# A change to a kernel

A Trainium2 kernel in raw Bass. Each change is traced through the code before it is run; then its result is given, and at the end why.

## The inputs

From the reference program:

~~~python
kernel_name = 'mk_vit_tower_cls_d1_tok_img768_r4_b27b77'
~~~

The reference program's inputs, by name, type and shape:

~~~text
x: float32 [64, 3, 224, 224]
cls_tok: float32 [1, 1, 192]
L0_tok_W_proj: float32 [192, 768]
L0_tok_b_proj: float32 [192]
L0_attn_wq: float32 [4, 192, 192]
L0_attn_wk: float32 [4, 192, 192]
L0_attn_wv: float32 [4, 192, 192]
L0_attn_wo: float32 [4, 192, 192]
L0_attn_w_gate: float32 [192, 768]
L0_attn_w_up: float32 [192, 768]
L0_ffn_gate_w: float32 [192, 4]
L0_ffn_gate_b: float32 [4]
L0_ffn_gate_center: float32 [4]
L0_ffn_w1: float32 [4, 192, 768]
L0_ffn_b1: float32 [4, 768]
L0_ffn_w2: float32 [4, 768, 192]
L0_ffn_b2: float32 [4, 192]
~~~

## The kernel

This version passes the check below. Parts that the changes do not touch are left out, as marked.

~~~python
from contextlib import ExitStack
import concourse.bass as bass
from concourse import mybir
F32 = mybir.dt.float32
F16 = mybir.dt.float16
ALU = mybir.AluOpType
ACT = mybir.ActivationFunctionType
AX_X = mybir.AxisListType.X
IMGS = 64
PAIR = 2
STEPS = IMGS // PAIR
TOK = 197
TP = PAIR * TOK
D = 192
KB = 96
DB = D // KB
PATCH = 768
PKT = PATCH // 128
E = 4
HD = 16
G = E * D // KB
HG = KB // HD
HU = HG // 2
HP = HG // 2
KS, QS = 3, 2
VW = 2 * HD + 1
WIN = 64
HID = 768
HM = HID // 128
ROWS = (128, TOK - 128)
QW = (0, 128)
KW0 = (0, TOK - 2 * 69)
KWN = (128, 138)
UNITS = G * 8
WSCALE = 256.0
INV = 1.0 / WSCALE
# ... lines 37 to 40 left out
def tile_of(tt):
    half, img = tt // 2, tt % 2
    return half, img, TOK * img + 128 * half, ROWS[half]
def unit_of(u):
    return u // 8, u // 4 % 2, u // 2 % 2, u % 2
def twos_of(g):
    return [(0, 3, 3 * (g // 3), g % 3)] if g < 6 else [(0, 2, 6, g - 6), (2, 1, g, 2)]
def vit_layer(nc, x_t, wp, tok_bias, wqkv, wo, wgu, gate_w, gate_bc, w1, b1, w2, b2, ident, mask_id,
              masks, out):
    with ExitStack() as ctx:
        def sb(name, shape, dt=F32):
            return ctx.enter_context(nc.sbuf_tensor(name, shape, dt))
        def sem(name):
            return ctx.enter_context(nc.semaphore(name))
        wp_s = sb("wp_s", [128, 2, PKT, D], F16)
        wqkv_s = sb("wqkv_s", [128, 2, 3, 2, E * D], F16)
        wgu_s = sb("wgu_s", [128, 2, 2 * E, 2 * D], F16)
        w1_s = sb("w1_s", [128, 2, 2, E, HID], F16)
        w2_s = sb("w2_s", [128, 2, E, HM, D], F16)
        gate_s = sb("gate_s", [128, 2, 2, E], F16)
        b2_s = sb("b2_s", [E, 2, D], F16)
        b1_s = sb("b1_s", [128, E, HM])
        tok_bias_s = sb("tok_bias_s", [128, 2, D])
# ... lines 64 to 68 left out
        x_s = sb("x_s", [128, 2, PKT, TP], F16)
        h_next = sb("h_next", [128, 4, D])
        h = sb("h", [128, 4, D])
        z = sb("z", [128, 4, 256])
        zt1 = sb("zt1", [128, 3, TP], F16)
        zt2 = sb("zt2", [128, 3, TP], F16)
# ... lines 75 to 79 left out
        qt_f, kt_f = sb("qt_f", [128, 2 * G * TP], F16), sb("kt_f", [128, 2 * G * TP], F16)
# ... lines 81 to 84 left out
        ot = qt_f[:].rearrange("p (e c t) -> p e c t", e=E, c=4)
# ... lines 86 to 88 left out
        XR, PR = 4, 3
        p_s = sb("p_s", [128, XR * HU * KWN[1]])
        sig = p_s[:, 0:4 * D].rearrange("p (t d) -> p t d", t=4)
        gated = p_s[:, 4 * D:8 * D].rearrange("p (t d) -> p t d", t=4)
        smin = sb("smin", [128, XR, HU])
        pt = sb("pt", [128, PR, 2, HU * KWN[1]], F16)
# ... lines 95 to 102 left out
        GR = 3
        gel = sb("gel", [128, GR, TP])
        ht_f = sb("ht_f", [128, 2 * HM * TP], F16)
        ht = ht_f[:].rearrange("p (s m t) -> p s m t", s=2, m=HM)
        x_raw = ht_f[:].bitcast(F32).rearrange("p (k t) -> p k t", k=PKT)
        acc = sb("acc", [128, 4, D])
        bank = [ctx.enter_context(nc.psum_tensor(f"bank{n}", [128, 512], F32)) for n in range(8)]
        const_in = sem("const_in")
        stage_in = sem("stage_in")
        x_in = sem("x_in")
        y_out = sem("y_out")
# ... lines 114 to 120 stand in the diff
            x_hi x_lo""".split()
        S = {n: sem(n) for n in names}
        nums = sorted(s.num for s in S.values())
        assert nums == list(range(nums[0], nums[0] + len(nums)))
# ... lines 125 to 146 left out
        ]
        D_PASSES = ((0, 0, 0), (0, 0, 1), (1, 0, 0), (0, 1, 2), (1, 1, 2))
        def product(psum, passes):
# ... lines 150 to 160 stand in the diff
                if ready:
                    pe.wait_ge(S[ready], tt + 1)
                for blk in range(2):
                    mm = nc.tensor.transpose(bank[b0 + blk][:, c0:c0 + rows],
                                             z[0:rows, tt, 128 * blk:128 * blk + 128], ident_s[0:rows, 0:rows])
            mm.then_inc(S[done], 1)
        def high_of(act, b0, target, done, his):
            act.wait_ge(S[done], 1)
            for blk in range(2):
                nc.scalar.copy(target[:, 2 * blk, :], bank[b0 + blk][:, 0:TP]).then_inc(S[his], 1)
        def low_of(dve, b0, target, his, los):
            dve.wait_ge(S[his], 1)
            nc.vector.tensor_tensor(target[:, 1, :], bank[b0][:, 0:TP], target[:, 0, :],
                                    ALU.subtract).then_inc(S[los], 1)
            dve.wait_ge(S[his], 2)
            nc.vector.tensor_tensor(target[64:128, 2, :], bank[b0 + 1][64:128, 0:TP], target[64:128, 2, :],
                                    ALU.subtract).then_inc(S[los], 1)
        class Chain:
            def __init__(self, dve):
                self.dve, self.n = dve, 0
            def __call__(self, ins):
                self.n += 1
                ins.then_inc(S["dve_own"], 1)
                self.dve.wait_ge(S["dve_own"], self.n)
        def moments(chain, src, tt):
            half, img, _, rows = tile_of(tt)
            chain(nc.vector.bn_stats(stats[0:rows, tt, :], src[0:rows, tt, :]))
            chain(nc.vector.bn_aggr(mv[0:rows, tt, :], stats[0:rows, tt, :]))
            if img == 1:
                nc.vector.tensor_scalar(veps[0:rows, 2 * half:2 * half + 2], mv[0:rows, tt - 1:tt + 1, 1],
                                        LN_EPS, None, ALU.add).then_inc(S["var_ready"], 1)
        def inverse_std(pool, times):
            for half in range(2):
                t0, rows = 2 * half, ROWS[half]
                pool.wait_ge(S["var_ready"], 2 * times + half + 1)
                nc.gpsimd.tensor_tensor(rstd[0:rows, t0:t0 + 2], veps[0:rows, t0:t0 + 2],
                                        power[0:rows, t0:t0 + 2], ALU.pow).then_inc(S["rstd_ready"], 1)
        def normalise(dve, times, src, z, ready, tt):
            half, _, _, rows = tile_of(tt)
            dve.wait_ge(S["rstd_ready"], 2 * times + half + 1)
            for z0, z_n, s0 in ((0, D, 0), (D, 64, 128)):
                ins = nc.vector.tensor_scalar(z[0:rows, tt, z0:z0 + z_n], src[0:rows, tt, s0:s0 + z_n],
# ... lines 203 to 218 stand in the diff
                mm = product(bank[6][0:rows, E * tt:E * tt + E],
                             [(zt2[:, zi, c0:c0 + rows], gate_s[:, s, blk, :]) for s, blk, zi in D_PASSES])
            mm.then_inc(S["lg_mm"], 1)
        def choose(dve, chain):
            dve.wait_ge(S["lg_mm"], 1)
            for half in range(2):
                rows, t0 = ROWS[half], 2 * half
# ... lines 226 to 239 left out
                nc.vector.tensor_scalar(onehot_inv[0:rows, t0:t0 + 2, :], oh, INV, None,
                                        ALU.mult).then_inc(S["onehot_ready"], 1)
        def turn_onehot(pe):
# ... lines 243 to 247 left out
            mm.then_inc(S["oht_mm"], 1)
        def copy_onehot(dve):
            dve.wait_ge(S["oht_mm"], 1)
            nc.vector.tensor_copy(oht[:], bank[7][0:E, 0:TP]).then_inc(S["oht_ready"], 1)
        def bias2(pe):
            pe.wait_ge(S["oht_ready"], 1)
            for tt in range(4):
                half, img, c0, rows = tile_of(tt)
                mm = product(bank[6 + half][0:rows, D * img:D * img + D],
                             [(oht[:, c0:c0 + rows], b2_s[:, s, :]) for s in range(2)])
                if img == 1:
                    mm.then_inc(S["b2_mm"], 1)
        def add_bias2(dve):
# ... lines 261 to 310 stand in the diff
            for tt in range(4):
                half, img, _, rows = tile_of(tt)
                sp.wait_ge(S["acc_ready"], 2 + 4 * (E - 1) + tt + 1)
                sp.dma_start(out[pair, img, 128 * half:128 * half + rows, :],
                             acc[0:rows, tt, :]).then_inc(y_out, 16)
        with nc.Block() as block:
            @block.sync
            def _(sp):
                sp.dma_start(x_raw, x_t[0]).then_inc(x_in, 16)
                consts = [(ident_s, ident), (mask_id_s, mask_id), (masks_s, masks),
                          (tok_bias_s, tok_bias), (b1_s, b1)]
                sp.dma_start(gate_bc_s[:], gate_bc).then_inc(y_out, 16)
                sp.dma_start(wo_raw, wo).then_inc(const_in, 16)
                sp.dma_start(wgu_raw, wgu).then_inc(const_in, 16)
                for n, (stage, c0, cols, rows, src, _, _, free) in enumerate(splits):
                    if free:
                        sp.wait_ge(split_lo, free)
                    sp.dma_start(stage[0:rows, c0:c0 + cols], src).then_inc(stage_in, 16)
                    sp.wait_ge(stage_in, 16 * (n + 1))
                for dst, src in consts:
                    sp.dma_start(dst[:], src).then_inc(const_in, 16)
                sp.wait_ge(const_in, 16 * (2 + len(consts)))
            @block.scalar
            def _(act):
                for n, (stage, c0, cols, rows, _, target, scale, _) in enumerate(splits):
                    act.wait_ge(stage_in, 16 * (n + 1))
                    nc.scalar.activation(target(0), stage[0:rows, c0:c0 + cols], ACT.Copy,
                                         scale=scale).then_inc(split_hi, 1)
                for g in range(2 * E):
                    act.wait_ge(merge_mm, g + 1)
                    nc.scalar.activation(wgu_s[:, 0, g, :], bank[g][:, 0:2 * D], ACT.Copy,
                                         scale=WSCALE).then_inc(split_hi, 1)
                act.wait_ge(x_in, 16)
                nc.scalar.copy(x_s[:, 0], x_raw).then_inc(split_hi, 1)
            @block.vector
            def _(dve):
                for n, (stage, c0, cols, rows, _, target, scale, _) in enumerate(splits):
                    dve.wait_ge(split_hi, n + 1)
                    nc.vector.scalar_tensor_tensor(out=target(1), in0=stage[0:rows, c0:c0 + cols],
                                                   scalar=scale, in1=target(0), op0=ALU.mult,
                                                   op1=ALU.subtract).then_inc(split_lo, 1)
                for g in range(2 * E):
                    dve.wait_ge(split_hi, len(splits) + g + 1)
                    nc.vector.scalar_tensor_tensor(out=wgu_s[:, 1, g, :], in0=bank[g][:, 0:2 * D],
                                                   scalar=WSCALE, in1=wgu_s[:, 0, g, :], op0=ALU.mult,
                                                   op1=ALU.subtract).then_inc(split_lo, 1)
                dve.wait_ge(split_hi, len(splits) + 2 * E + 1)
                nc.vector.tensor_tensor(x_s[:, 1], x_raw, x_s[:, 0], ALU.subtract).then_inc(split_lo, 1)
                dve.wait_ge(split_lo, 4)
                nc.vector.memset(v[:, :, :, :, 2 * HD:VW], 1.0)
                nc.vector.memset(power[:], -0.5)
                for e in range(E):
                    nc.vector.memset(rank_s[:, e:e + 1], float(E - e))
            @block.tensor
            def _(pe):
                pe.wait_ge(const_in, 16 * 2)
                for g in range(2 * E):
                    e, i0 = g // 2, g % 2 * 128
                    for k in range(DB):
                        mm = nc.tensor.matmul(bank[g][:, 0:2 * D], wo_raw[:, k, e, i0:i0 + 128],
                                              wgu_raw[:, e * DB + k, :], start=(k == 0), stop=(k == DB - 1))
                    mm.then_inc(merge_mm, 1)
        with nc.Block() as block:
            @block.sync
            def _(sp):
# ... lines 376 to 383 stand in the diff
                high_of(act, 4, zt1, "z1t_mm", "z1t_hi")
            @block.gpsimd
            def _(pool):
                inverse_std(pool, 0)
# ... lines 388 to 403 stand in the diff
                return bank[n % PB][0:ROWS[j // 4], 0:2 * D]
            return bank[n % PB][0:KB, 0:TP]
        def proj_target(n, part):
            kind, j = proj[n]
            if kind == "v":
                half, img, _, rows = tile_of(j // 2)
                return v[0:rows, img, 2 * half, 24 * (j % 2):24 * (j % 2) + 24, part * HD:part * HD + HD]
            return (kt if kind == "k" else qt)[:, j, part, :]
        def proj_src(n):
            p = proj_psum(n)
            return p.rearrange("p (h d) -> p h d", d=HD) if proj[n][0] == "v" else p
        def proj_scale(n):
# ... lines 416 to 423 stand in the diff
        def split_heads(ap):
            return ap.rearrange("p (h k) -> p h k", h=HU)
        def shift_on_dve(u):
# ... lines 427 to 443 stand in the diff
            with nc.Block(no_gpsimd_drain=True) as block:
                @block.sync
                def _(sp):
                    def stack(g):
                        sp.wait_ge(S["proj_lo"], len(proj) if g >= 3 else 2 * 3)
# ... lines 449 to 471 left out
                def _(pe):
                    turn(pe, z, None, 6, "z2t_mm")
                    for n, (kind, j) in enumerate(proj):
# ... lines 475 to 481 left out
                        if n >= PB:
                            pe.wait_ge(S["proj_lo"], n - PB + 1)
                        if kind == "v":
                            _, _, c0, rows = tile_of(j // 2)
                            w0 = 2 * D * (j % 2)
                            passes = [(zt1[:, zi, c0:c0 + rows], wqkv_s[:, s, 2, blk, w0:w0 + 2 * D])
                                      for s, blk, zi in D_PASSES]
                        else:
                            m = 0 if kind == "q" else 1
                            passes = [(wqkv_s[:, s, m, blk, KB * j:KB * j + KB], zt1[:, zi, :])
                                      for s, blk, zi in D_PASSES]
                        product(proj_psum(n), passes).then_inc(S["proj_mm"], 1)
                    def scores(u):
                        g, half, hh, img = unit_of(u)
                        q0, rows = TOK * img + QW[half], ROWS[half]
                        k0, kn = TOK * img + KW0[half], KWN[half]
                        if u % 8 == 0:
# ... lines 499 to 504 stand in the diff
                                         start=True, stop=False)
                        for two, j0, j1 in ((0, 0, 2), (1, 2, 3)) if hh == 0 else ((1, 0, 1), (2, 1, 3)):
                            h0 = HU * hh
                            mm = nc.tensor.matmul(ps[:, j0 * kn:j1 * kn], qst[:, g % QS, two, q0:q0 + rows],
                                                  kst[:, g % KS, h0 + j0:h0 + j1, k0:k0 + kn],
                                                  start=False, stop=(j1 == HU))
                        mm.then_inc(S["scores_mm"], 1)
                    def turn_p(u):
                        _, half, _, _ = unit_of(u)
                        rows, kn, nk = ROWS[half], KWN[half], (128, 69)[half]
# ... lines 515 to 522 stand in the diff
                    def times_v(u):
                        g, half, hh, img = unit_of(u)
# ... lines 525 to 530 stand in the diff
                            pe.wait_ge(S["o_copied"], w)
                        for j in range(HU):
                            head = HG * g + HU * hh + j
                            passes = []
                            for b in range(1 + half):
                                c = ((1 + half) * j + b) * nk
                                passes += [(pt[0:nk, u % PR, s, c:c + rows], v[0:nk, img, half + b, head, :])
                                           for s in range(2)]
                            mm = product(o_bank(rows)[:, img, HU * hh + j, :], passes)
# ... lines 540 to 591 stand in the diff
                        nc.scalar.activation(proj_target(n, 0), proj_src(n), ACT.Copy,
                                             scale=proj_scale(n)).then_inc(S["proj_hi"], 1)
                        if n == PB:
                            act.wait_ge(x_in, 16 * i + 32)
                            nc.scalar.copy(x_s[:, 0], x_raw).then_inc(S["x_hi"], 1)
                    for s in range(PIPE):
                        w = window_at(s, LAG_OC)
                        if w is not None:
# ... lines 600 to 603 left out
                            nc.scalar.copy(o_raw[0:rows, w % 2], o_bank(rows)).then_inc(S["o_copied"], 1)
                        u = s - LAG_T
                        if 0 <= u < UNITS:
                            half = unit_of(u)[1]
                            nk, n = (128, 69)[half], HU * KWN[half]
# ... lines 609 to 615 stand in the diff
                            rows, kn = ROWS[half], KWN[half]
                            if shift_on_dve(s):
                                act.wait_ge(S["shifted"], 1 + sum(shift_on_dve(j) for j in range(s)))
                                ins = nc.scalar.activation(p_slot(s), p_slot(s), ACT.Exp, scale=-1.0)
                            else:
                                act.wait_ge(S["min_ready"], s + 1)
                                if s >= XR:
                                    act.wait_ge(S["pt_mm"], s - XR + 1)
                                for j in range(HU):
                                    ins = nc.scalar.activation(
# ... lines 626 to 647 stand in the diff
                        half, g = w % 2, w // 2
                        e, gp, rows = g // 2, g % 2, ROWS[half]
                        o = o_e[0:rows, e % 2, 2 * half:2 * half + 2]
# ... lines 651 to 654 left out
                        nc.gpsimd.tensor_tensor(mine, o_raw[0:rows, w % 2, :, :, 0:HD],
                                                o_raw[0:rows, w % 2, :, :, HD:2 * HD],
                                                ALU.add).then_inc(S["o_summed"], 1)
# ... lines 658 to 660 left out
                        if gp == 1:
                            twice = o[:, :, D:256].rearrange("p t (h d) -> p t h d", d=HD)
                            nc.gpsimd.tensor_tensor(twice, mine[:, :, 2:HG], rcp[:, :, 2:HG].broadcast_to(
                                [rows, PAIR, HG - 2, HD]), ALU.mult).then_inc(S["o_twice"], 1)
                            pool.wait_ge(S["o_twice"], 2 * e + half + 1)
                        nc.gpsimd.tensor_tensor(mine, mine, rcp.broadcast_to([rows, PAIR, HG, HD]),
# ... lines 667 to 679 stand in the diff
                    low_of(dve, 6, zt2, "z2t_hi", "z2t_lo")
                    for n in range(len(proj)):
                        dve.wait_ge(S["proj_hi"], n + 1)
                        nc.vector.scalar_tensor_tensor(out=proj_target(n, 1), in0=proj_src(n),
                                                       scalar=proj_scale(n), in1=proj_target(n, 0),
                                                       op0=ALU.mult, op1=ALU.subtract).then_inc(S["proj_lo"], 1)
                        if n == AT_CHOOSE:
                            choose(dve, chain)
# ... lines 688 to 693 stand in the diff
                        if s < UNITS:
                            half = unit_of(s)[1]
                            rows, kn = ROWS[half], KWN[half]
                            ps = split_heads(bank[s % 2][0:rows, 0:HU * kn])
# ... lines 698 to 700 left out
                            if shift_on_dve(s):
# ... lines 702 to 704 left out
                                nc.vector.tensor_tensor(split_heads(p_slot(s)), ps,
                                                        least.unsqueeze(2).broadcast_to([rows, HU, kn]),
                                                        ALU.subtract).then_inc(S["shifted"], 1)
                        u = s - LAG_T
                        if 0 <= u < UNITS:
# ... lines 710 to 716 stand in the diff
                        if w is not None:
                            rows = ROWS[w % 2]
                            dve.wait_ge(S["o_copied"], w + 1)
                            if w >= 2:
# ... lines 721 to 760 stand in the diff
            def _(sp):
                store(sp, STEPS - 1)
                sp.wait_ge(y_out, 64 * STEPS + 80)
            @block.tensor
            def _(pe):
                turn(pe, z, None, 6, "z2t_mm")
                pe.wait_ge(S["z2t_lo"], 2)
# ... lines 768 to 794 stand in the diff
    import numpy as np
    f = np.float32
    def rows(a, kb):
# ... lines 798 to 811 left out
        for two, n, j0, row in twos_of(g):
# ... lines 813 to 818 left out
    for half in range(2):
# ... lines 820 to 853 left out
~~~

## The check

Each version is built for the chip and then run in the instruction-level simulator with its race detector on. The run must end, and the outputs must be finite and agree with the reference within bounds. A version can fail by a data race, a semaphore race, a deadlock, NaN or inf, wrong values, a read of memory that it has not written, or a refusal by the build. The simulator fills memory that was never written with NaN and refuses most reads of bytes that still belong to an earlier tile.

## Change 1, to the kernel above

~~~diff
--- before.py
+++ after.py
@@ -114,7 +114,7 @@
         split_hi = sem("split_hi")
         split_lo = sem("split_lo")
         merge_mm = sem("merge_mm")
-        names = """patch_mm z1_ready z2_ready z1t_mm z1t_hi z1t_lo z2t_mm z2t_hi z2t_lo var_ready rstd_ready
+        names = """patch_mm embedded z1_ready z2_ready z1t_mm z1t_hi z1t_lo z2t_mm z2t_hi z2t_lo var_ready rstd_ready
             proj_mm proj_hi proj_lo v_dup stacked0 stacked1 stacked2 scores_mm min_ready shifted p_ready pt_mm pt_hi pt_lo pv_mm
             o_copied o_summed o_rcp_ready o_twice o_ready ot_mm ot_hi ot_lo gu_mm sig_ready dve_own h_moved
             lg_mm onehot_ready oht_mm oht_ready b2_mm acc_ready hid_mm gel_ready ht_hi ht_lo ffn_mm
@@ -150,11 +150,21 @@
             for n, (stat, mov) in enumerate(passes):
                 mm = nc.tensor.matmul(psum, stat, mov, start=(n == 0), stop=(n == len(passes) - 1))
             return mm
-        def patch_tile(tt):
+        PATCH_BANK, PATCH_PARTS = 2, 3
+        def patch_psum(tt):
+            return bank[PATCH_BANK][0:tile_of(tt)[3], D * (tt % 2):D * (tt % 2) + D]
+        def patch_part(pe, n):
+            tt, part = divmod(n, PATCH_PARTS)
             _, _, c0, rows = tile_of(tt)
-            product(bank[tt][0:rows, 0:D], [(x_s[:, s, k, c0:c0 + rows], wp_s[:, m, k, :])
-                                            for k in range(PKT) for s, m in ((0, 0), (0, 1), (1, 0))]
-                    ).then_inc(S["patch_mm"], 1)
+            if part == 0 and tt == 2:
+                pe.wait_ge(S["embedded"], 1)
+            passes = [(x_s[:, s, k, c0:c0 + rows], wp_s[:, m, k, :])
+                      for k in range(PKT) for s, m in ((0, 0), (0, 1), (1, 0))]
+            size = len(passes) // PATCH_PARTS
+            for p in range(size * part, size * part + size):
+                mm = nc.tensor.matmul(patch_psum(tt), *passes[p], start=(p == 0), stop=(p == len(passes) - 1))
+            if part == PATCH_PARTS - 1:
+                mm.then_inc(S["patch_mm"], 1)
         def turn(pe, z, ready, b0, done):
             for tt in range(4):
                 _, _, c0, rows = tile_of(tt)
@@ -203,16 +213,12 @@
                                               mv[0:rows, tt, 0:1], rstd[0:rows, tt:tt + 1], ALU.subtract,
                                               ALU.mult)
             ins.then_inc(S[ready], 1)
-        def embed(dve, chain):
-            for tt in range(4):
-                half, _, _, rows = tile_of(tt)
-                dve.wait_ge(S["patch_mm"], tt + 1)
-                chain(nc.vector.scalar_tensor_tensor(out=h_next[0:rows, tt, :], in0=bank[tt][0:rows, 0:D],
-                                                     scalar=INV, in1=tok_bias_s[0:rows, half, :],
-                                                     op0=ALU.mult, op1=ALU.add))
-                moments(chain, h_next, tt)
-            for tt in range(4):
-                normalise(dve, 0, h_next, z, "z1_ready", tt)
+        def add_token_bias(half):
+            rows, t0 = ROWS[half], 2 * half
+            return nc.vector.scalar_tensor_tensor(
+                out=h_next[0:rows, t0:t0 + 2, :],
+                in0=bank[PATCH_BANK][0:rows, 0:2 * D].rearrange("p (t d) -> p t d", t=2), scalar=INV,
+                in1=tok_bias_s[0:rows, half:half + 1, :].broadcast_to([rows, 2, D]), op0=ALU.mult, op1=ALU.add)
         def logits():
             for tt in range(4):
                 _, _, c0, rows = tile_of(tt)
@@ -261,50 +267,69 @@
             for half in range(2):
                 rows, t0 = ROWS[half], 2 * half
                 dve.wait_ge(S["b2_mm"], half + 1)
-                nc.vector.tensor_tensor(acc[0:rows, t0:t0 + 2, :], acc[0:rows, t0:t0 + 2, :],
+                nc.vector.tensor_tensor(acc[0:rows, t0:t0 + 2, :], h[0:rows, t0:t0 + 2, :],
                                         bank[6 + half][0:rows, 0:2 * D].rearrange("p (t d) -> p t d", t=2),
                                         ALU.add).then_inc(S["acc_ready"], 1)
-        def hidden_mm(pe, e):
-            for m in range(HM):
-                a = HM * e + m
-                if a >= 2:
-                    pe.wait_ge(S["gel_ready"], a - 1)
-                product(bank[5 + a % 2][:, 0:TP], [(w1_s[:, s, blk, e, 128 * m:128 * m + 128], zt2[:, zi, :])
-                                                   for s, blk, zi in D_PASSES]).then_inc(S["hid_mm"], 1)
-        def hidden_act(act, e):
-            for m in range(HM):
-                a = HM * e + m
-                act.wait_ge(S["hid_mm"], a + 1)
-                if a >= GR:
-                    act.wait_ge(S["ht_lo"], a - GR + 1)
-                nc.scalar.activation(gel[:, a % GR, :], bank[5 + a % 2][:, 0:TP], ACT.Gelu,
-                                     bias=b1_s[:, e, m:m + 1], scale=INV).then_inc(S["gel_ready"], 1)
-        def hidden_split(dve, e, in_loop):
-            for m in range(HM):
-                a = HM * e + m
-                dve.wait_ge(S["gel_ready"], a + 1)
-                if m == 0 and e == 0 and in_loop:
-                    dve.wait_ge(S["x_lo"], 1)
-                if m == 0 and e >= 1:
-                    dve.wait_ge(S["ffn_mm"], 4 * e)
-                nc.vector.tensor_copy(ht[:, 0, m, :], gel[:, a % GR, :]).then_inc(S["ht_hi"], 1)
-                dve.wait_ge(S["ht_hi"], a + 1)
-                nc.vector.tensor_tensor(ht[:, 1, m, :], gel[:, a % GR, :], ht[:, 0, m, :],
-                                        ALU.subtract).then_inc(S["ht_lo"], 1)
+        HID_BANK, OUT_BANK, EARLY = 6, 4, 2
+        def hidden_mm(pe, a):
+            e, m = divmod(a, HM)
+            if a >= 2:
+                pe.wait_ge(S["gel_ready"], a - 1)
+            product(bank[HID_BANK + a % 2][:, 0:TP],
+                    [(w1_s[:, s, blk, e, 128 * m:128 * m + 128], zt2[:, zi, :]) for s, blk, zi in D_PASSES]
+                    ).then_inc(S["hid_mm"], 1)
         def expert_mm(pe, b):
             e, tt = b // 4, b % 4
             _, _, c0, rows = tile_of(tt)
             pe.wait_ge(S["ht_lo"], HM * (e + 1))
-            pe.wait_ge(S["acc_ready"], 2 + b)
-            product(bank[7][0:rows, 0:D], [(ht[:, s, m, c0:c0 + rows], w2_s[:, w, e, m, :])
-                                           for m in range(HM) for s, w in ((0, 0), (0, 1), (1, 0))]
+            pe.wait_ge(S["acc_ready"], 2 + max(b - 1, 0))
+            product(bank[OUT_BANK + b % 2][0:rows, 0:D], [(ht[:, s, m, c0:c0 + rows], w2_s[:, w, e, m, :])
+                                                          for m in range(HM) for s, w in ((0, 0), (0, 1), (1, 0))]
                     ).then_inc(S["ffn_mm"], 1)
+        def experts_pe(pe):
+            for m in range(HM):
+                hidden_mm(pe, m)
+            for e in range(E):
+                if e + 1 < E:
+                    for m in range(EARLY):
+                        hidden_mm(pe, HM * (e + 1) + m)
+                for tt in range(4):
+                    expert_mm(pe, 4 * e + tt)
+                if e + 1 < E:
+                    for m in range(EARLY, HM):
+                        hidden_mm(pe, HM * (e + 1) + m)
+        def gelu(act, a):
+            e, m = divmod(a, HM)
+            act.wait_ge(S["hid_mm"], a + 1)
+            if a >= GR:
+                act.wait_ge(S["ht_lo"], a - GR + 1)
+            nc.scalar.activation(gel[:, a % GR, :], bank[HID_BANK + a % 2][:, 0:TP], ACT.Gelu,
+                                 bias=b1_s[:, e, m:m + 1], scale=INV).then_inc(S["gel_ready"], 1)
+        def hidden_high(act, a):
+            act.wait_ge(S["gel_ready"], a + 1)
+            nc.scalar.copy(ht[:, 0, a % HM, :], gel[:, a % GR, :]).then_inc(S["ht_hi"], 1)
+        def experts_act(act):
+            for e in range(E):
+                for m in range(EARLY):
+                    gelu(act, HM * e + m)
+                if e >= 1:
+                    act.wait_ge(S["ffn_mm"], 4 * e)
+                for m in range(EARLY):
+                    hidden_high(act, HM * e + m)
+                for m in range(EARLY, HM):
+                    gelu(act, HM * e + m)
+                    hidden_high(act, HM * e + m)
+        def hidden_low(pool, e):
+            for a in range(HM * e, HM * e + HM):
+                pool.wait_ge(S["ht_hi"], a + 1)
+                nc.gpsimd.tensor_tensor(ht[:, 1, a % HM, :], gel[:, a % GR, :], ht[:, 0, a % HM, :],
+                                        ALU.subtract).then_inc(S["ht_lo"], 1)
         def add_expert(dve, b):
             e, tt = b // 4, b % 4
             rows = tile_of(tt)[3]
             dve.wait_ge(S["ffn_mm"], b + 1)
             dve.wait_ge(S["acc_ready"], 2 + b)
-            nc.vector.scalar_tensor_tensor(out=acc[0:rows, tt, :], in0=bank[7][0:rows, 0:D],
+            nc.vector.scalar_tensor_tensor(out=acc[0:rows, tt, :], in0=bank[OUT_BANK + b % 2][0:rows, 0:D],
                                            scalar=onehot_inv[0:rows, tt, e:e + 1], in1=acc[0:rows, tt, :],
                                            op0=ALU.mult, op1=ALU.add).then_inc(S["acc_ready"], 1)
         def store(sp, pair):
@@ -376,8 +401,8 @@
                 sp.dma_start(x_raw, x_t[1]).then_inc(x_in, 16)
             @block.tensor
             def _(pe):
-                for tt in range(4):
-                    patch_tile(tt)
+                for n in range(4 * PATCH_PARTS):
+                    patch_part(pe, n)
                 turn(pe, z, "z1_ready", 4, "z1t_mm")
             @block.scalar
             def _(act):
@@ -388,16 +413,26 @@
             @block.vector
             def _(dve):
                 nc.vector.memset(kst, 0.0)
-                embed(dve, Chain(dve))
+                chain = Chain(dve)
+                for half in range(2):
+                    dve.wait_ge(S["patch_mm"], 2 * half + 2)
+                    add_token_bias(half).then_inc(S["embedded"], 1)
+                    dve.wait_ge(S["embedded"], half + 1)
+                    for img in range(PAIR):
+                        moments(chain, h_next, 2 * half + img)
+                for tt in range(4):
+                    normalise(dve, 0, h_next, z, "z1_ready", tt)
                 low_of(dve, 4, zt1, "z1t_hi", "z1t_lo")
                 dve.wait_ge(S["z1t_mm"], 1)
                 nc.vector.memset(z[:], 0.0)
-                nc.vector.memset(acc[:], 0.0)
+                nc.vector.memset(h[:], 0.0)
         nc.all_engine_barrier(sems_to_clear=per_turn)
         qk = [(kind, j) for j in range(G) for kind in ("k", "q")]
         proj = qk[:6] + [("v", n) for n in range(8)] + qk[6:]
         v_first, PB = 6, 6
         AT_LOGITS, AT_CHOOSE, AT_ONEHOT, AT_BIAS2, AT_ADD2 = 4, 6, 12, 16, 19
+        def last_use(b):
+            return max(n for n in range(len(proj)) if n % PB == b) + 1
         def proj_psum(n):
             kind, j = proj[n]
             if kind == "v":
@@ -416,8 +451,10 @@
             return -INV * HD ** -0.5 if proj[n][0] == "q" else INV
         def stacks_done(g):
             return sum(16 * 9 * len(twos_of(n)) for n in range(g % 3, g + 1, 3))
+        T_BANK, O_BANK, OT_BANK = 3, 5, 6
+        GU_BANKS = (2, 0, 1, 3)
         def o_bank(rows):
-            return bank[4][0:rows, 0:PAIR * HG * VW].rearrange("p (i h c) -> p i h c", i=PAIR, h=HG)
+            return bank[O_BANK][0:rows, 0:PAIR * HG * VW].rearrange("p (i h c) -> p i h c", i=PAIR, h=HG)
         def p_slot(u):
             c0 = u % XR * HU * KWN[1]
             return p_s[0:ROWS[unit_of(u)[1]], c0:c0 + HU * KWN[unit_of(u)[1]]]
@@ -427,17 +464,18 @@
             return u % 4 in DVE_SHIFTS
         LAG_T, LAG_PV = 2, 3
         LAG_OC, LAG_OR = 4, 5
-        OT_STEP = 28
-        HID_STEP = 1
-        OUT_STEPS = (4, 7, 10, 13)
+        OT_STEP = 22
+        PATCH_STEP = 12
+        PATCH_GAP = 2
         PIPE = 16 * (E - 1) + OT_STEP + 1
         def window_at(s, lag):
             u = s - lag
             return u // 4 if 0 <= u < UNITS and u % 4 == 3 else None
-        def hidden_at(s):
-            return s // 16 if s < UNITS and s % 16 == HID_STEP else None
-        def output_at(s):
-            return 4 * (s // 16) + OUT_STEPS.index(s % 16) if 0 <= s < UNITS and s % 16 in OUT_STEPS else None
+        def patch_at(s):
+            n, half = s - PATCH_STEP, 2 * PATCH_PARTS
+            if 0 <= n < half:
+                return n
+            return n - PATCH_GAP if half <= n - PATCH_GAP < 2 * half else None
         def turned_at(s):
             return (s - OT_STEP) // 16 if s >= OT_STEP and (s - OT_STEP) % 16 == 0 else None
         with nc.Fori(0, STEPS) as i:
@@ -499,6 +537,8 @@
                             pe.wait_ge(S[f"stacked{g % 3}"], stacks_done(g))
                         if u >= 2:
                             pe.wait_ge(S["p_ready"], u - 1)
+                        else:
+                            pe.wait_ge(S["proj_lo"], last_use(u))
                         ps = bank[u % 2][0:rows, 0:HU * kn]
                         m0 = half * HU * KWN[0]
                         nc.tensor.matmul(ps, mask_id_s[0:rows, 0:rows], masks_s[0:rows, m0:m0 + HU * kn],
@@ -515,8 +555,10 @@
                         pe.wait_ge(S["p_ready"], u + 1)
                         if u >= 2:
                             pe.wait_ge(S["pt_lo"], u - 1)
+                        else:
+                            pe.wait_ge(S["proj_lo"], last_use(T_BANK + u))
                         for b in range(HU * kn // nk):
-                            mm = nc.tensor.transpose(bank[2 + u % 2][0:nk, b * nk:b * nk + rows],
+                            mm = nc.tensor.transpose(bank[T_BANK + u % 2][0:nk, b * nk:b * nk + rows],
                                                      p_slot(u)[:, b * nk:b * nk + nk],
                                                      ident_s[0:rows, 0:rows])
                         mm.then_inc(S["pt_mm"], 1)
@@ -525,6 +567,8 @@
                         w = u // 4
                         rows, nk = ROWS[half], (128, 69)[half]
                         pe.wait_ge(S["pt_lo"], u + 1)
+                        if u == 0:
+                            pe.wait_ge(S["proj_lo"], last_use(O_BANK))
                         if u == 4:
                             pe.wait_ge(S["v_dup"], 32)
                         if u % 4 == 0 and w >= 1:
@@ -540,52 +584,55 @@
                         mm.then_inc(S["pv_mm"], 1)
                     def turn_o(e):
                         pe.wait_ge(S["o_ready"], 4 * e + 4)
+                        if e == 0:
+                            pe.wait_ge(S["acc_ready"], 2)
+                        else:
+                            pe.wait_ge(S["ot_lo"], 2 * e)
                         for blk in range(2):
                             for tt in range(4):
                                 _, _, c0, rows = tile_of(tt)
-                                mm = nc.tensor.transpose(bank[5 + blk][:, c0:c0 + rows],
+                                mm = nc.tensor.transpose(bank[OT_BANK + blk][:, c0:c0 + rows],
                                                          o_e[0:rows, e % 2, tt, 128 * blk:128 * blk + 128],
                                                          ident_s[0:rows, 0:rows])
                             mm.then_inc(S["ot_mm"], 1)
-                    pe.wait_ge(S["proj_lo"], len(proj))
-                    pe.wait_ge(S["acc_ready"], 2)
+                    def gate_up(tt, experts):
+                        _, _, c0, rows = tile_of(tt)
+                        passes = [(ot[:, e, zi, c0:c0 + rows], wgu_s[:, s, 2 * e + blk, :])
+                                  for e in range(E) for s, blk, zi in D_PASSES]
+                        for n in range(len(D_PASSES) * experts[0], len(D_PASSES) * (experts[-1] + 1)):
+                            mm = nc.tensor.matmul(bank[GU_BANKS[tt]][0:rows, 0:2 * D], *passes[n],
+                                                  start=(n == 0), stop=(n == len(passes) - 1))
+                        return mm
                     for s in range(PIPE):
                         if s < UNITS:
                             scores(s)
+                        n = patch_at(s)
+                        if n is not None:
+                            if n == 0:
+                                pe.wait_ge(S["x_lo"], 1)
+                            patch_part(pe, n)
+                        tt = s - UNITS
+                        if 0 <= tt < 4:
+                            if tt == 0:
+                                pe.wait_ge(S["ot_lo"], 2 * (E - 1))
+                                pe.wait_ge(S["embedded"], 2)
+                            pe.wait_ge(S["pt_lo"] if tt == 3 else S["p_ready"], UNITS)
+                            gate_up(tt, range(0, E - 1))
                         if 0 <= s - LAG_T < UNITS:
                             turn_p(s - LAG_T)
                         if 0 <= s - LAG_PV < UNITS:
                             times_v(s - LAG_PV)
-                        e = hidden_at(s)
-                        if e is not None:
-                            if e >= 2:
-                                pe.wait_ge(S["ot_lo"], 2 * (e - 1))
-                            hidden_mm(pe, e)
-                        b = output_at(s)
-                        if b is not None:
-                            expert_mm(pe, b)
                         e = turned_at(s)
                         if e is not None:
-                            pe.wait_ge(S["gel_ready"], HM * min(e + 2, E))
-                            if e >= 1:
-                                pe.wait_ge(S["ot_lo"], 2 * e)
                             turn_o(e)
-                    pe.wait_ge(S["pt_lo"], UNITS)
-                    for tt in range(4):
-                        patch_tile(tt)
-                    pe.wait_ge(S["acc_ready"], 2 + 4 * E)
+                    turn(pe, z, "z1_ready", T_BANK + 1, "z1t_mm")
                     pe.wait_ge(S["ot_lo"], 2 * E)
                     for tt in range(4):
-                        _, _, c0, rows = tile_of(tt)
-                        product(bank[4 + tt][0:rows, 0:2 * D],
-                                [(ot[:, e, zi, c0:c0 + rows], wgu_s[:, s, 2 * e + blk, :])
-                                 for e in range(E) for s, blk, zi in D_PASSES]).then_inc(S["gu_mm"], 1)
-                        if tt == 2:
-                            turn(pe, z, "z1_ready", 0, "z1t_mm")
+                        gate_up(tt, range(E - 1, E)).then_inc(S["gu_mm"], 1)
+                    pe.wait_ge(S["z1t_lo"], 2)
+                    experts_pe(pe)
                 @block.scalar
                 def _(act):
-                    nc.scalar.copy(h[:, 0:2], h_next[:, 0:2])
-                    nc.scalar.copy(h[0:ROWS[1], 2:4], h_next[0:ROWS[1], 2:4]).then_inc(S["h_moved"], 1)
                     high_of(act, 6, zt2, "z2t_mm", "z2t_hi")
                     for n in range(len(proj)):
                         act.wait_ge(S["proj_mm"], n + 1)
@@ -609,7 +656,7 @@
                             act.wait_ge(S["pt_mm"], u + 1)
                             if u >= PR:
                                 act.wait_ge(S["pv_mm"], u - PR + 1)
-                            nc.scalar.copy(pt[0:nk, u % PR, 0, 0:n], bank[2 + u % 2][0:nk, 0:n]
+                            nc.scalar.copy(pt[0:nk, u % PR, 0, 0:n], bank[T_BANK + u % 2][0:nk, 0:n]
                                            ).then_inc(S["pt_hi"], 1)
                         if s < UNITS:
                             half = unit_of(s)[1]
@@ -626,22 +673,19 @@
                                         p_slot(s)[:, j * kn:j * kn + kn], bank[s % 2][0:rows, j * kn:j * kn + kn],
                                         ACT.Exp, scale=-1.0, bias=smin[0:rows, s % XR, j:j + 1])
                             ins.then_inc(S["p_ready"], 1)
-                        e = hidden_at(s)
-                        if e is not None:
-                            hidden_act(act, e)
                         e = turned_at(s)
                         if e is not None:
                             for blk in range(2):
                                 act.wait_ge(S["ot_mm"], 2 * e + blk + 1)
-                                nc.scalar.copy(ot[:, e, 2 * blk, :], bank[5 + blk][:, 0:TP]
+                                nc.scalar.copy(ot[:, e, 2 * blk, :], bank[OT_BANK + blk][:, 0:TP]
                                                ).then_inc(S["ot_hi"], 1)
+                    high_of(act, T_BANK + 1, zt1, "z1t_mm", "z1t_hi")
                     for tt in range(4):
                         rows = tile_of(tt)[3]
                         act.wait_ge(S["gu_mm"], tt + 1)
-                        nc.scalar.activation(sig[0:rows, tt, :], bank[4 + tt][0:rows, 0:D], ACT.Exp,
+                        nc.scalar.activation(sig[0:rows, tt, :], bank[GU_BANKS[tt]][0:rows, 0:D], ACT.Exp,
                                              scale=-INV).then_inc(S["sig_ready"], 1)
-                        if tt == 2:
-                            high_of(act, 0, zt1, "z1t_mm", "z1t_hi")
+                    experts_act(act)
                 @block.gpsimd
                 def _(pool):
                     def divide(w):
@@ -667,13 +711,18 @@
                                                 ALU.mult).then_inc(S["o_ready"], 1)
                     pool.wait_ge(S["x_hi"], 1)
                     nc.gpsimd.tensor_tensor(x_s[:, 1], x_raw, x_s[:, 0], ALU.subtract).then_inc(S["x_lo"], 1)
-                    for g in range(G):
-                        if g >= 1:
-                            divide(2 * g - 1)
-                        divide(2 * g)
+                    pool.wait_ge(S["acc_ready"], 2)
+                    nc.gpsimd.tensor_copy(h[:, 0:2], h_next[:, 0:2])
+                    nc.gpsimd.tensor_copy(h[0:ROWS[1], 2:4], h_next[0:ROWS[1], 2:4]).then_inc(S["h_moved"], 1)
+                    for w in range(2 * G - 2):
+                        divide(w)
+                    inverse_std(pool, 0)
+                    divide(2 * G - 2)
                     divide(2 * G - 1)
-                    inverse_std(pool, 0)
+                    hidden_low(pool, 0)
                     inverse_std(pool, 1)
+                    for e in range(1, E):
+                        hidden_low(pool, e)
                 @block.vector
                 def _(dve):
                     chain = Chain(dve)
@@ -688,6 +737,7 @@
                         if n == AT_ONEHOT + 1:
                             copy_onehot(dve)
                         if n == AT_ADD2:
+                            dve.wait_ge(y_out, 64 * i + 16)
                             add_bias2(dve)
                     shifts = 0
                     for s in range(PIPE):
@@ -710,7 +760,7 @@
                             half = unit_of(u)[1]
                             nk, n = (128, 69)[half], HU * KWN[half]
                             dve.wait_ge(S["pt_hi"], u + 1)
-                            nc.vector.tensor_tensor(pt[0:nk, u % PR, 1, 0:n], bank[2 + u % 2][0:nk, 0:n],
+                            nc.vector.tensor_tensor(pt[0:nk, u % PR, 1, 0:n], bank[T_BANK + u % 2][0:nk, 0:n],
                                                     pt[0:nk, u % PR, 0, 0:n], ALU.subtract
                                                     ).then_inc(S["pt_lo"], 1)
                         w = window_at(s, LAG_OR)
@@ -721,40 +771,46 @@
                                 dve.wait_ge(S["o_ready"], w - 1)
                             nc.vector.reciprocal(o_rcp[0:rows, w % 2], o_raw[0:rows, w % 2, :, :, 2 * HD:VW]
                                                  ).then_inc(S["o_rcp_ready"], 1)
-                        e = hidden_at(s)
-                        if e is not None:
-                            hidden_split(dve, e, True)
-                        b = output_at(s - 1)
-                        if b is not None:
-                            add_expert(dve, b)
+                        n = patch_at(s - 1)
+                        if n is not None and (n + 1) % (2 * PATCH_PARTS) == 0:
+                            half = n // (2 * PATCH_PARTS)
+                            if half == 0:
+                                dve.wait_ge(S["h_moved"], 1)
+                            dve.wait_ge(S["patch_mm"], 2 * half + 2)
+                            add_token_bias(half).then_inc(S["embedded"], 1)
+                        if s == UNITS:
+                            dve.wait_ge(S["embedded"], 2)
+                            for tt in range(4):
+                                moments(chain, h_next, tt)
+                        if s == UNITS + 2:
+                            for tt in range(4):
+                                normalise(dve, 0, h_next, z, "z1_ready", tt)
                         e = turned_at(s)
                         if e is not None:
                             dve.wait_ge(S["ot_hi"], 2 * e + 1)
-                            nc.vector.tensor_tensor(ot[:, e, 1, :], bank[5][:, 0:TP], ot[:, e, 0, :],
+                            nc.vector.tensor_tensor(ot[:, e, 1, :], bank[OT_BANK][:, 0:TP], ot[:, e, 0, :],
                                                     ALU.subtract).then_inc(S["ot_lo"], 1)
                             dve.wait_ge(S["ot_hi"], 2 * e + 2)
-                            nc.vector.tensor_tensor(ot[64:128, e, 2, :], bank[6][64:128, 0:TP],
+                            nc.vector.tensor_tensor(ot[64:128, e, 2, :], bank[OT_BANK + 1][64:128, 0:TP],
                                                     ot[64:128, e, 2, :], ALU.subtract).then_inc(S["ot_lo"], 1)
-                    embed(dve, chain)
-                    dve.wait_ge(S["h_moved"], 1)
-                    dve.wait_ge(y_out, 64 * i + 80)
+                    low_of(dve, T_BANK + 1, zt1, "z1t_hi", "z1t_lo")
                     for tt in range(4):
                         rows = tile_of(tt)[3]
-                        sg, gu = sig[0:rows, tt, :], gated[0:rows, tt, :]
+                        sg, gu, gu_psum = sig[0:rows, tt, :], gated[0:rows, tt, :], bank[GU_BANKS[tt]]
                         dve.wait_ge(S["sig_ready"], tt + 1)
                         chain(nc.vector.tensor_scalar(sg, sg, 1.0, None, ALU.add))
                         chain(nc.vector.reciprocal(sg, sg))
-                        chain(nc.vector.scalar_tensor_tensor(out=gu, in0=bank[4 + tt][0:rows, 0:D], scalar=INV,
+                        chain(nc.vector.scalar_tensor_tensor(out=gu, in0=gu_psum[0:rows, 0:D], scalar=INV,
                                                              in1=sg, op0=ALU.mult, op1=ALU.mult))
-                        chain(nc.vector.scalar_tensor_tensor(out=gu, in0=bank[4 + tt][0:rows, D:2 * D],
+                        chain(nc.vector.scalar_tensor_tensor(out=gu, in0=gu_psum[0:rows, D:2 * D],
                                                              scalar=INV, in1=gu, op0=ALU.mult, op1=ALU.mult))
-                        chain(nc.vector.tensor_tensor(acc[0:rows, tt, :], h[0:rows, tt, :], gu, ALU.add))
-                        moments(chain, acc, tt)
-                        if tt == 2:
-                            low_of(dve, 0, zt1, "z1t_hi", "z1t_lo")
-                    dve.wait_ge(S["z1t_mm"], 1)
-                    for tt in range(4):
-                        normalise(dve, 1, acc, z, "z2_ready", tt)
+                        chain(nc.vector.tensor_tensor(h[0:rows, tt, :], h[0:rows, tt, :], gu, ALU.add))
+                        moments(chain, h, tt)
+                    for b in range(4 * E):
+                        add_expert(dve, b)
+                        if b == 3:
+                            for tt in range(4):
+                                normalise(dve, 1, h, z, "z2_ready", tt)
             nc.all_engine_barrier(sems_to_clear=per_turn)
         with nc.Block() as block:
             @block.sync
@@ -768,27 +824,24 @@
                 logits()
                 turn_onehot(pe)
                 bias2(pe)
-                for e in range(E):
-                    if e == 0:
-                        pe.wait_ge(S["acc_ready"], 2)
-                    hidden_mm(pe, e)
-                    for tt in range(4):
-                        expert_mm(pe, 4 * e + tt)
+                pe.wait_ge(S["acc_ready"], 2)
+                experts_pe(pe)
             @block.scalar
             def _(act):
                 high_of(act, 6, zt2, "z2t_mm", "z2t_hi")
+                experts_act(act)
+            @block.gpsimd
+            def _(pool):
                 for e in range(E):
-                    hidden_act(act, e)
+                    hidden_low(pool, e)
             @block.vector
             def _(dve):
                 low_of(dve, 6, zt2, "z2t_hi", "z2t_lo")
                 choose(dve, Chain(dve))
                 copy_onehot(dve)
                 add_bias2(dve)
-                for e in range(E):
-                    hidden_split(dve, e, False)
-                    for tt in range(4):
-                        add_expert(dve, 4 * e + tt)
+                for b in range(4 * E):
+                    add_expert(dve, b)
 def layouts(x, cls_tok, L0_tok_W_proj, L0_tok_b_proj, L0_attn_wq, L0_attn_wk, L0_attn_wv, L0_attn_wo,
             L0_attn_w_gate, L0_attn_w_up, L0_ffn_gate_w, L0_ffn_gate_b, L0_ffn_gate_center, L0_ffn_w1,
             L0_ffn_b1, L0_ffn_w2, L0_ffn_b2):
~~~

### Trace

1. Hunks in order.
- Names: adds `embedded`.
- `patch_part`: 12 parts, all four tiles in bank 2, replacing `patch_tile`.
- `embed` gives way to `add_token_bias(half)`, two tiles per instruction.
- `add_bias2`: `acc = h + bank[6 + half]`.
- Experts: hidden in banks 6/7, output in banks 4/5. High halves go to ScalarE and low halves to GpSimd.
- Prologue: new parts, `embedded` counts, `h` memset.
- `last_use`, `T_BANK=3`, `O_BANK=5`, `OT_BANK=6`, `GU_BANKS=(2,0,1,3)`.
- `OT_STEP` 28 -> 22; patch steps; `PIPE` = 71.
- PE loop: per-bank `proj_lo` waits, patch parts, split gate_up, experts at the end.
- ScalarE, GpSimd, VectorE loops follow. `y_out` wait moves to AT_ADD2 as `64*i + 16`. Epilogue uses the new experts.

2. Bank reuse after projection. G = 8, `len(proj)` = 24, PB = 6. `last_use(0)` = 19, `last_use(1)` = 20, banks 3, 4, 5: 22, 23, 24. The waits for u = 0 and 1 cover scores, turn_p and times_v. Bank 2's last projection is n = 20, and its first patch part at s = 12 follows the wait for 24 in `times_v(0)`. Closed.

3. Patch schedule: n = 0..5 at s = 12..17, n = 6..11 at s = 20..25. VectorE runs `add_token_bias(0)` at s = 18 after `patch_mm` 2 and `h_moved`. PE at s = 20 waits `embedded` 1 before tile 2. Tile 3 follows it. Does `h_moved` arrive? GpSimd needs `acc_ready` 2, which AT_ADD2 = 19 gives before the step loop. No cycle; the second half is added at s = 26.

4. Two tiles in one bank: tile 1's `start` clears bits of tile 0, already complete, not its data. Nothing accumulates on tile 0 afterwards, so values survive.

5. Gate_up: s = 64..67 use banks 2, 0, 1, 3. Waits: `embedded` 2, `p_ready` 64, and `pt_lo` 64 for bank 3. `ot_lo` 6 was due from e = 2 at s = 54. `p_ready` 64 comes from ScalarE at s = 63, which depends on PE work of at most s = 63. Only n = 0 starts each group, and the expert 3 passes continue it with no other write to those banks between. Bank 4 is free for `turn` by `pt_lo` 64. Bank 5 is free because `turn_o(3)` waits `o_ready` 16, which follows `o_copied` 16. Closed.

6. GpSimd order: `inverse_std(pool, 0)` after windows 0..13 needs `var_ready` 2 from VectorE at s = 64. Does VectorE block before? Its reciprocal for w = 14 at s = 64 needs `o_ready` 13, given by divide(12). At s = 68, w = 15 needs 14, given by divide(13). `normalise` at s = 66 then gets `rstd_ready` 2. No deadlock.

7. Experts, HM = 6. gelu(3) waits `ht_lo` 1, and GpSimd supplies it after high(0). For e = 1, PE issues hidden 6, 7, then experts waiting `ht_lo` 6. ScalarE runs gelu 6, 7 (`ht_lo` 4, 5), then `ffn_mm` 4. GpSimd's `inverse_std(1)` waits `var_ready` 4, produced before the add_expert loop. The last, a = 23, waits `gel_ready` 22 and `ht_lo` 21. The chain runs through. Low parts read SBUF only, legal on GpSimd.

8. `OT_STEP` and the overlay. `ot = qt_f[:].rearrange("p (e c t) -> p e c t", e=E, c=4)`: each e spans 4·TP elements. `qt_f` has 2·G·TP elements, indexed `qt[:, j, part, :]`; its exact view line is left out, but j by part by TP fits 16·TP. On that reading, ot e covers q projections j = 2e and 2e + 1. For e = 1, slots 4..7: c = 0, 1 are j = 2, and c = 2 is slot 6, which is j = 3, part 0. The ScalarE copy `ot[:, e, 2 * blk, :]` with blk = 1 writes that slot.

9. Who still reads j = 3? `twos_of(g)` for g < 6 gives `(0, 3, 3 * (g // 3), g % 3)`. Group 5 takes its three twos from j = 3, 4, 5 at row 2; groups 3 and 4 take theirs from the same projections. The wait inside `stack`, `len(proj) if g >= 3 else 2 * 3`, agrees: groups 0..2 need only the first six projections, k and q of j = 0..2. So the stacking DMAs of group 5 read j = 3 in `qt_f`.

10. When are those DMAs known complete? PE waits `stacked{g % 3}` to `stacks_done(g)` only at u % 8 == 0. Group 5 starts at u = 40, s = 40. `turned_at(s)` now gives s = 22, 38, 54, 70. For e = 1, s = 38: PE has waited for group 4 at u = 32 (stacked1), and for stacked2 only to group 2's count at u = 16. Nothing in `turn_o(1)` helps: `o_ready` 8 and `ot_lo` 2 concern attention output. ScalarE waits only `ot_mm`; VectorE only `ot_hi`. With the former value e = 1 fell at s = 44, past the wait at u = 40.

11. Other e values. e = 0 at s = 22 covers j = 0, 1, read by groups 0..2, and stacked2 was waited at s = 16. e = 2 at s = 54 covers j = 4, 5, after the group 5 wait at 40. e = 3 at s = 70 covers j = 6, 7, after group 7's wait at 56. Only e = 1 is exposed. QS = 2 makes group 5 reuse group 3's slot, so its q DMAs plausibly cannot start before scores through u = 31, close to s = 38. The sync lines are partly left out, but they can delay the DMAs, not make ScalarE wait for them. A DMA is complete only at its full semaphore count, so issue order gives nothing.

12. `acc` stores. In the loop, `dve.wait_ge(y_out, 64 * i + 16)` covers the stores of earlier iterations: 16 for gate_bc plus 64 each. The removed `y_out` wait of `64 * i + 80` used to cover iteration 31's own stores. The epilogue's `add_bias2(dve)` writes `acc` with no printed `y_out` wait, while `acc` stores of iteration 31 may be in flight. Unless a left-out sync line waits, this is a second unordered read and write.

13. Weighing. Bank moves, expert chain and gate_up split hold. The first fault met is in the first loop trip: the write of `ot[:, 1, 2, :]` at s = 38 is not ordered against group 5's stacking DMA reads of q projection j = 3. The epilogue `acc` overwrite is a later one of the same kind. Forecast: the race detector reports a data race.

Verdict before the run: it fails with a data race (chance of passing: 8 in 100).

### Result

The version failed with a data race.

~~~text
RaceCondition: Single-core race (core 0)
WRITE(qt_f) without proper synchronization with prior op READ(qt_f) that updates stacked2 to 208, but this WRITE only waited on stacked2 >= 144. The prior op is SDMA packets on HWDGE queue of SP (qSPDynamicHW) engines 0,1,2,3,4,5,6,7,8,9,10,11,12,13,14,15 (#67 on engine 0).
Prior Instruction I-447 :  SP DMACopy out=[dt.float16@stacks_f_set+310866:[[9456, 32], [394, 3], [1, 394]]] in=[dt.float16@qt_f_set+405820:[[6304, 32], [788, 3], [1, 394]]] queue=qSPDynamicHW mode=Copy oob_is_err=True cce_op=AluOpType.bypass single_packet=False ant_dge_precooked=False  update:S[stacked2]+=16
Current Instruction I-3088 : ACT TensorCopy wait:S[ot_mm]>=4 out=[dt.float16@qt_f_set+2364:[[6304, 128], [1, 394]]] in=[dt.float32@bank7_set:[[512, 128], [1, 394]]]  update:S[ot_hi]++1
~~~

## Trying a fix

Steps 8 to 10 found it: WRITE(qt_f) is ScalarE's `ot[:, 1, 2, :]` copy, `ot_mm>=4`, at offset 2364. It waited on `stacked2 >= 144`, group 2's total; group 5's DMA reaches 208. ScalarE needs `stacks_done(5)`, 288. Step 12's epilogue `acc` write also needs a `y_out` wait.

~~~diff
--- before.py
+++ after.py
@@ -676,4 +676,6 @@
                         e = turned_at(s)
                         if e is not None:
+                            if e == 1:
+                                act.wait_ge(S["stacked2"], stacks_done(5))
                             for blk in range(2):
                                 act.wait_ge(S["ot_mm"], 2 * e + blk + 1)
@@ -840,4 +842,5 @@
                 choose(dve, Chain(dve))
                 copy_onehot(dve)
+                dve.wait_ge(y_out, 64 * STEPS + 16)
                 add_bias2(dve)
                 for b in range(4 * E):
~~~

The count 288 is the last that `stacked2` reaches, so every group 5 read precedes the copy. ScalarE has issued exponentials through u = 38, enough for PE to reach its own wait at u = 40, so no cycle shows. The count 64 * STEPS + 16 covers `gate_bc` and the 32 loop stores; the epilogue stores come after `add_bias2`. What remains is a hidden fault in the many moved banks or in the left-out sync lines. Chance of passing: 74 in 100.

The patched version passed the check.

The pass confirms that the query race is gone and no deadlock was added; the patched version was not run on a chip. It cures the fault: ScalarE now really waits for the readers. It gives up any overlap of that `ot` copy with group 5's stacking DMAs, and keeps `OT_STEP = 22`. The try's ground for no cycle was false: PE reaches `scores(40)` only after `times_v(36)` at s = 39, which waits `o_copied` 9, and ScalarE makes that ninth copy at s = 39, behind its new wait. The patch is free of a deadlock only because group 5's stacking DMAs need nothing that comes after this wait; their own waits are partly in left-out sync lines, so the evidence for that is the pass. The `y_out` wait was not run alone.

## Why change 1 failed

The deciding rule is that an engine's write must be ordered after the full completion of every earlier DMA that reads the bytes. It is in the message, and the Trainium skill's DMA page agrees: only the full count shows that a DMA is done. Before the change, `OT_STEP = 28` put e = 1 at s = 44, after PE's wait at u = 40. A chip has no such order either, so the stacked queries could be corrupted.

The trace in hindsight. Steps 8 to 11 decided it and hold. The message confirms the layout that step 8 had to infer from a left-out view line. Step 11's estimate of when group 5's DMAs start rested on left-out sync lines; the message does not time them. Step 12's second fault was not reported. The patched version adds a wait there: 16 for `gate_bc` plus 64 for the four stores of each of the 32 loop trips. Whether it would race alone was not run, and left-out sync lines could already hold such a wait.

To carry over. When a change moves an engine's write earlier into a buffer that overlays another, list every DMA that still reads the overlaid slots and check that its full completion count is waited for before the new position. When a completion wait is relaxed inside a loop, check the epilogue code that relied on it.
